# A change to a kernel

A Trainium2 kernel in raw Bass. Each change is traced through the code before it is run; then its result is given, and at the end why.

## The inputs

From the reference program:

~~~python
kernel_name = 'mk_gnn_resnorm_d2_gnn_r8_7e9587'
~~~

The reference program's inputs, by name, type and shape:

~~~text
x: float32 [12500, 96]
src: int32 [212500]
dst: int32 [212500]
edge_attr_96: float32 [212500, 96]
L0_gnn_W: float32 [96, 96]
L0_gnn_b: float32 [96]
L1_gnn_Wq: float32 [96, 96]
L1_gnn_bq: float32 [96]
L1_gnn_Wk: float32 [96, 96]
L1_gnn_bk: float32 [96]
L1_gnn_We: float32 [96, 96]
L1_gnn_be: float32 [96]
L1_gnn_Wv: float32 [96, 96]
L1_gnn_bv: float32 [96]
~~~

## The kernel

This version passes the check below. Parts that the changes do not touch are left out, as marked.

~~~python
from contextlib import ExitStack
import concourse.bass as bass
from concourse import mybir
from concourse.alu_op_type import AluOpType as ALU
FP32 = mybir.dt.float32
I32 = mybir.dt.int32
U16 = mybir.dt.uint16
BF16 = mybir.dt.bfloat16
ACT = mybir.ActivationFunctionType
AX = mybir.AxisListType
DVE_ENGINE = mybir.EngineType.DVE
PE_ENGINE = mybir.EngineType.PE
SP_ENGINE = mybir.EngineType.SP
P = 128
NODES, EDGES, D, HEADS = 12500, 212500, 96, 8
HD = D // HEADS
NT = -(-NODES // P)
ET = -(-EDGES // P)
LAST_ROWS = NODES - (NT - 1) * P
G = 4
RING = 4
BODY = G * RING
TURNS = -(-(ET + NT - 1) // BODY)
SCOLS = -(-((TURNS + 1) * BODY) // P)
# ... lines 25 to 33 stand in the diff
    with ctx:
        def sb(name, shape, dt=FP32):
            return ctx.enter_context(nc.sbuf_tensor(name, shape, dt))
        def ps(name, shape, dt=FP32):
            return ctx.enter_context(nc.psum_tensor(name, shape, dt))
        def sem(name):
            return ctx.enter_context(nc.semaphore(name))
        table0 = nc.dram_tensor("table0", (NT * P, W0), FP32, kind="Internal").ap()
        table1 = nc.dram_tensor("table1", (NT * P, 2 * D), FP32, kind="Internal").ap()
        steps_dram = nc.dram_tensor("steps_dram", (4, STEPS), I32, kind="Internal").ap()
        xs = sb("xs", [P, NT, D])
        sums = sb("sums", [P, NT * W0])
        qs = sb("qs", [P, NT * D])
        rows = sb("rows", [P, RING, G, W0])
        onehot = sb("onehot", [P, RING, G, P])
        score = sb("score", [P, G, HEADS])
        idx = sb("idx", [P, RING, G], I32)
        src_t = sb("src_t", [P, STEPS], U16)
        rel_t = sb("rel_t", [P, STEPS], BF16)
        step_tab = sb("step_tab", [4, STEPS], I32)
        iota_n = sb("iota_n", [P, P])
        ident = sb("ident", [P, P])
# ... lines 56 to 65 stand in the diff
            for c in shape:
                n *= c
            t = home[0:parts, used[0]:used[0] + n]
            used[0] += n
            if dt != FP32:
                t = t.bitcast(dt)
            if len(shape) == 2:
                t = t.rearrange("p (a b) -> p a b", b=shape[1])
            if len(shape) == 3:
                t = t.rearrange("p (a b c) -> p a b c", b=shape[1], c=shape[2])
            return t
        ids_g = carve(qs, [SCOLS, 2 * P], I32)
        rel_s = carve(qs, [SCOLS, P])
        src_s = carve(qs, [SCOLS, P])
        hit = carve(qs, [ET])
        small = carve(qs, [5, SCOLS])
        pack = carve(qs, [4, SCOLS])
        pack_i = carve(qs, [P], I32, 4 * SCOLS)
        step_i = carve(qs, [SCOLS], I32)
        iota_p = carve(qs, [P], I32)
        iota_s = carve(qs, [SCOLS], I32)
        assert used[0] <= NT * D
        last_i = rows[:, :, :, :].rearrange("p a b c -> p (a b c)")[:, 0:ET].bitcast(I32)
        end_step = onehot[:, :, :, :].rearrange("p a b c -> p (a b c)")[:, 0:ET]
        used[0] = NT * W1
        ea = carve(sums, [RING, G, P], parts=D + 1)
        onehot_t = carve(sums, [2, G, P])
        vals = carve(sums, [2, G, W1])
        prod = carve(sums, [G, D])
        iota_e = carve(sums, [ET], I32)
# ... lines 96 to 116 stand in the diff
        s_ids = sem("s_ids")
        s_tin = sem("s_tin")
        s_tps = sem("s_tps")
        s_tcp = sem("s_tcp")
        s_pack = sem("s_pack")
        s_tab = sem("s_tab")
# ... lines 123 to 224 stand in the diff
            pool.iota(iota_p, pattern=[[1, P]], base=0, channel_multiplier=0).then_inc(s_iota, 1)
            pool.iota(iota_s, pattern=[[P, SCOLS]], base=0, channel_multiplier=1).then_inc(s_iota, 1)
            pool.wait_ge(s_iota, 3)
            pool.memset(xt[D:D + 1, :, :], 1.0).then_inc(s_iota, 1)
            pool.wait_ge(s_iota, 4)
            pool.memset(ident[:, :], 1.0).then_inc(s_iota, 1)
# ... lines 231 to 244 stand in the diff
                    pool.nop(nofuse=True)
                    for u in range(G):
# ... lines 247 to 265 stand in the diff
                    pool.nop(nofuse=True)
                    for u in range(G):
# ... lines 268 to 273 stand in the diff
            for c in range(2 * SCOLS // 4 + 1):
                if c < 2 * SCOLS // 4:
                    pe.wait_ge(s_tin, 1 + (4 * c >= SCOLS))
                    if c:
                        pe.wait_ge(s_tcp, c)
                    for u in range(4):
                        n = 4 * c + u
                        m = rel_s[:, n, :] if n < SCOLS else src_s[:, n - SCOLS, :]
                        last = nc.tensor.transpose(ps_misc[:, u * P:(u + 1) * P], m, ident[:, :])
                    last.then_inc(s_tps, 1)
                else:
                    pe.wait_ge(s_tcp, c)
                    nc.tensor.transpose(ps_misc[0:4 * SCOLS, 0:P], pack[:, :, :].rearrange("p q j -> p (q j)"),
                                        ident[:, :]).then_inc(s_tps, 1)
            with pe.Fori(0, TURNS) as i:
                for r in range(RING):
                    pe.wait_ge(s_hot, i * RING + (r + 1))
                    pe.wait_ge(s_rows[r], i * (16 * G) + 16 * G)
                    for u in range(G):
# ... lines 293 to 323 stand in the diff
                    last = nc.tensor.transpose(ps_t[:, u, :], onehot[:, r, u, :], ident[:, :])
                last.then_inc(s_tr, 1)
                pe.wait_ge(s_ea[r], turn)
                for u in range(G):
                    last = nc.tensor.matmul(ps_e[r % 2][:, u * D:(u + 1) * D], ea[:, r, u, :], we_sb[:, :],
                                            start=True, stop=True)
                last.then_inc(s_eu, 1)
                offs = step_values(PE_ENGINE, 2, at, (NT - 1) * D)
                pe.wait_ge(s_trc, n)
                for u in range(G):
                    last = nc.tensor.matmul(ps_q[r % 2][:, u * D:(u + 1) * D], onehot_t[:, r % 2, u, :],
                                            qs[:, bass.ds(offs[u], D)], start=True, stop=True)
                last.then_inc(s_qe, 1)
            def sum_values(r, n):
                pe.wait_ge(s_vals, n)
                for u in range(G):
                    last = nc.tensor.matmul(ps_sum1[r % 2][:, u, :], onehot[:, r, u, :], vals[:, r % 2, u, :],
                                            start=True, stop=True)
                last.then_inc(s_sum1, 1)
            pe.wait_ge(s_tab, 32)
            pe.wait_ge(s_ones, 1)
            scores_ahead(0, 0, 1, 16 * G)
            for r in range(RING):
                if r:
                    sum_values(r - 1, r)
                scores_ahead((r + 1) * G, (r + 1) % RING, r + 2, 16 * G * (1 + (r == RING - 1)))
            with pe.Fori(1, TURNS) as i:
                for r in range(RING):
                    sum_values((r - 1) % RING, i * RING + r)
                    scores_ahead(i * BODY + (r + 1) * G, (r + 1) % RING, i * RING + (r + 2),
                                 i * (16 * G) + 16 * G * (1 + (r == RING - 1)))
            sum_values(RING - 1, TURNS * RING)
        @block.scalar
# ... lines 357 to 387 stand in the diff
            copy_onehot(0, 1)
            with act.Fori(0, TURNS) as i:
                for r in range(RING):
# ... lines 391 to 400 stand in the diff
            def link(ins):
                chain[0] += 1
                ins.then_inc(s_dve, 1)
                dve.wait_ge(s_dve, chain[0])
# ... lines 405 to 419 stand in the diff
            V.tensor_copy(step_i, pack[:, 3, :]).then_inc(s_step, 1)
            link(V.tensor_scalar(kc, kf, float(NT - 1), None, ALU.min))
            V.tensor_scalar(pack[:, 0, :], kc, float(W0), None, ALU.mult)
            V.tensor_scalar(pack[:, 1, :], kc, float(W1), None, ALU.mult)
# ... lines 424 to 435 stand in the diff
            last.then_inc(s_tin, 1)
            V.tensor_copy(src_s, ids_g[:, :, 0:P]).then_inc(s_tin, 1)
            for c in range(2 * SCOLS // 4):
                dve.wait_ge(s_tps, c + 1)
                for half in range(2):
                    n = 4 * c + 2 * half
                    t = rel_t if n < SCOLS else src_t
                    at = (n if n < SCOLS else n - SCOLS) * P
                    last = V.tensor_copy(t[:, at:at + 2 * P], ps_misc[:, half * 2 * P:(half + 1) * 2 * P])
# ... lines 445 to 454 stand in the diff
            def make_onehot(at, r, u, n, s):
                rel = rel_t[:, bass.ds(at, n)] if not isinstance(at, int) else rel_t[:, at:at + n]
                ins = V.tensor_tensor(onehot[:, r, u:u + n, :], iota_n[:, :].unsqueeze(1).to_broadcast([P, n, P]),
                                      rel.unsqueeze(2).to_broadcast([P, n, P]), ALU.is_equal)
                if s is not None:
                    ins.then_inc(s, 1)
            for r in range(RING):
# ... lines 462 to 470 stand in the diff
                    dve.wait_ge(s_sum, i * RING + (r + 1))
                    fill_slot(i * BODY + (BODY + r * G), r, s_slot)
                    for u in range(G):
                        dve.wait_ge(s_add, i * BODY + (r * G + u + 1))
                        acc = sums[:, bass.ds(offs[u], W0)]
# ... lines 476 to 512 stand in the diff
                    if u == 0:
                        dve.wait_ge(s_sum1, n)
                    dve.wait_ge(s_add1, done + (u + 1))
                    acc = sums[:, bass.ds(offs[u], W1)]
                    V.tensor_tensor(acc, acc, ps_sum1[r % 2][:, u, :], ALU.add).then_inc(s_add1, 1)
                return add
            def group(at, r, n, turn, before, mid):
                add = before or (lambda u: None)
                dve.wait_ge(s_rows1[r], turn)
                dve.wait_ge(s_qe, n)
                V.tensor_tensor(prod[:, :, :], rows[:, r, :, 0:D], ps_q[r % 2].rearrange("p (a b) -> p a b", b=D),
                                ALU.mult).then_inc(s_mid, 1)
                add(0)
                dve.wait_ge(s_mid, mid + 1)
                V.tensor_tensor(prod[:, :, :], prod[:, :, :], ps_e[r % 2].rearrange("p (a b) -> p a b", b=D),
                                ALU.mult).then_inc(s_mid, 1)
                add(1)
                dve.wait_ge(s_mid, mid + 2)
                V.tensor_reduce(score[:, :, :], prod[:, :, :].rearrange("p a (h d) -> p (a h) d", d=HD), AX.X,
                                ALU.add).then_inc(s_mid, 1)
                add(2)
                dve.wait_ge(s_mid, mid + 3)
                V.tensor_scalar(score[:, :, :], score[:, :, :], -CLIP, CLIP, ALU.max, ALU.min).then_inc(s_clip, 1)
                add(3)
                make_onehot(at + 2 * G, (r + 2) % RING, 0, G, s_hot1)
                dve.wait_ge(s_exp1, n)
                V.tensor_tensor(vals[:, r % 2, :, 0:D].rearrange("p a (h d) -> p a h d", d=HD),
                                rows[:, r, :, D:2 * D].rearrange("p a (h d) -> p a h d", d=HD),
                                vals[:, r % 2, :, D:W1].unsqueeze(3).to_broadcast([P, G, HEADS, HD]),
                                ALU.mult).then_inc(s_vals, 1)
                fill_slot(at + BODY, r, s_slot1)
# ... lines 544 to 549 left out
            with dve.Fori(1, TURNS) as i:
                for r in range(RING):
                    group(i * BODY + r * G, r, i * RING + (r + 1), i * (16 * G) + 16 * G,
                          add_sums(i * BODY + (r - 1) * G, (r - 1) % RING, i * RING + r, i * BODY + (r - 1) * G),
                          i * (3 * RING) + 3 * r)
            add = add_sums(TURNS * BODY - G, RING - 1, TURNS * RING, TURNS * BODY - G)
# ... lines 556 to 574 stand in the diff
    import concourse.bacc as bacc
    from concourse.bass_utils import run_bass_kernel_spmd
    x, src, dst, edge, w0, b0, wq, bq, wk, bk, we, be, wv, bv = (
        np.asarray(a) for a in (x, src, dst, edge_attr_96, L0_gnn_W, L0_gnn_b, L1_gnn_Wq, L1_gnn_bq, L1_gnn_Wk,
                                L1_gnn_bk, L1_gnn_We, L1_gnn_be, L1_gnn_Wv, L1_gnn_bv))
    x_pad = np.concatenate([x, np.zeros((NT * P - NODES, D), x.dtype)])
    src = np.concatenate([src, np.zeros(ET * P - EDGES, src.dtype)]).reshape(ET, P)
    dst = np.concatenate([dst, np.full(ET * P - EDGES, NT * P - 1, dst.dtype)]).reshape(ET, P)
    edge = np.concatenate([edge, np.zeros((ET * P - EDGES, D), edge.dtype)])
    arrays = {
        "in_x": x_pad,
        "in_ids": np.concatenate([src, dst], axis=1),
        "in_dst_last": dst[:, P - 1].reshape(1, ET),
        "in_edge_t": edge.reshape(ET, P, D).transpose(0, 2, 1),
        "in_w0": np.concatenate([w0, b0[None]]),
        "in_wqkv": np.concatenate([np.concatenate([wq, wk, wv], axis=1), np.concatenate([bq, bk, bv])[None]]),
        "in_we": np.concatenate([we, be[None]]),
# ... lines 592 to 596 left out
    out = nc.dram_tensor("out", (NODES, D), FP32, kind="ExternalOutput").ap()
    build(nc, *aps, out)
    return run_bass_kernel_spmd(nc, [arrays], core_ids=[0]).results[0]["out"]
~~~

## The check

Each version is built for the chip and then run in the instruction-level simulator with its race detector on. The run must end, and the outputs must be finite and agree with the reference within bounds. A version can fail by a data race, a semaphore race, a deadlock, NaN or inf, wrong values, a read of memory that it has not written, or a refusal by the build. The simulator fills memory that was never written with NaN and refuses most reads of bytes that still belong to an earlier tile.

## Change 1, to the kernel above

~~~diff
--- before.py
+++ after.py
@@ -25,9 +25,11 @@
 STEPS = SCOLS * P
 W0 = 2 * D
 W1 = D + HEADS
-PAIRS = NT // 2
+C = 7
+CHUNKS = NT // C
 BLOCKS = 7
 BT = NT // BLOCKS
+TINY = 1e-37
 EPS_MSG, EPS_LN, EPS_Z, CLIP = 1e-7, 1e-5, 1e-6, 5.0
 def build(nc, x, ids, dst_last, edge_t, w0, wqkv, we, out):
     ctx = ExitStack()
@@ -56,10 +58,15 @@
         w0_sb = sb("w0_sb", [D + 1, D])
         wqkv_sb = sb("wqkv_sb", [D + 1, 3 * D])
         we_sb = sb("we_sb", [D + 1, D])
-        xt = sb("xt", [D + 1, 2, P])
-        stage = sb("stage", [P, 2, D])
-        stat = sb("stat", [P, 2, NT])
-        gmax = sb("gmax", [P, 2])
+        xt = sb("xt", [D + 1, 2, C * P])
+        ys = sb("ys", [P, 2, C, D])
+        bn = sb("bn", [P, C, 6])
+        mv = sb("mv", [P, C, 2])
+        std = sb("std", [P, C])
+        scale = sb("scale", [P, 2, C, 2])
+        zr = sb("zr", [P, 2, C, HEADS])
+        xmax = sb("xmax", [P, BLOCKS])
+        gmax = sb("gmax", [P, 3])
         used = [0]
         def carve(home, shape, dt=FP32, parts=P):
             n = 1
@@ -96,21 +103,25 @@
         assert used[0] <= NT * W0
         sums0 = sums[:, :].rearrange("p (k c) -> p k c", c=W0)
         sums1 = sums[:, 0:NT * W1].rearrange("p (k c) -> p k c", c=W1)
-        kv_ring = rows[:, :, 0:2, :]
-        sq = sums0[:, :, 0:D]
-        sq1 = qs[:, :].rearrange("p (k c) -> p k c", c=D)
-        feat = sq1
-        ps_a = ps("ps_a", [P, 2, 2, 256])
-        ps_a2 = ps("ps_a2", [P, 2, 2, 256])
-        ps_sum0 = [ps_a, ps_a2]
-        ps_t = ps("ps_t", [P, G, P])
-        ps_x = [ps("ps_x0", [P, G, P]), ps("ps_x1", [P, G, P])]
-        ps_misc = ps("ps_misc", [P, 4 * P])
-        ps_e = [ps_a[:, 0].rearrange("p a b -> p (a b)")[:, 0:G * D], ps_a[:, 1].rearrange("p a b -> p (a b)")[:, 0:G * D]]
-        ps_q = [ps_a2[:, 0].rearrange("p a b -> p (a b)")[:, 0:G * D], ps_a2[:, 1].rearrange("p a b -> p (a b)")[:, 0:G * D]]
-        ps_sum1 = [ps_x[b][:, :, 0:W1] for b in range(2)]
-        s_in = sem("s_in")
-        s_x = sem("s_x")
+        kv_ring = rows[:, :, :, :].rearrange("p a b c -> p (a b c)")[:, 0:2 * C * 2 * D].rearrange(
+            "p (a k c) -> p a k c", a=2, c=2 * D)
+        feat = onehot[:, :, :, :].rearrange("p a b c -> p (a b c)")[:, 0:2 * C * D].rearrange(
+            "p (a k c) -> p a k c", a=2, c=D)
+        banks = ps("banks", [P, 8, 512])
+        flat = banks[:, :, :].rearrange("p a b -> p (a b)")
+        ps_sum0 = [banks[:, 2 * b:2 * b + 2, :].rearrange("p a (c d) -> p a c d", d=256) for b in range(2)]
+        ps_tr = flat[0:D, 0:C * P]
+        ps_qn = banks[:, 0:2, :]
+        ps_h = banks[:, 2:4, :]
+        ps_kv = banks[:, 4:8, :]
+        ps_e = [banks[:, b, 0:G * D] for b in range(2)]
+        ps_q = [banks[:, 2 + b, 0:G * D] for b in range(2)]
+        ps_t = banks[:, 4, :].rearrange("p (a b) -> p a b", b=P)
+        ps_sum1 = [banks[:, 5 + b, 0:G * W1].rearrange("p (a b) -> p a b", b=W1) for b in range(2)]
+        ps_misc = banks[:, 7, :]
+        s_last = sem("s_last")
+        s_x = [sem(f"s_xin{b}") for b in range(BLOCKS)]
+        s_w = sem("s_w")
         s_iota = sem("s_iota")
         s_dve = sem("s_dve")
         s_step = sem("s_step")
@@ -123,102 +134,125 @@
         s_gm = sem("s_gm")
         s_gall = sem("s_gall")
         s_gneg = sem("s_gneg")
+        s_m = sem("s_m")
         s_exp0 = sem("s_exp0")
         s_t0 = sem("s_t0")
-        s_t0w = sem("s_t0w")
+        s_t0w = [sem(f"s_t0w{b}") for b in range(BLOCKS)]
         s_slot = sem("s_slot")
         s_rows = [sem(f"s_rows{r}") for r in range(RING)]
         s_hot = sem("s_hot")
         s_sum = sem("s_sum")
+        s_add = sem("s_add")
+        s_fch = sem("s_fch")
         s_feat = sem("s_feat")
-        s_xps = sem("s_xps")
-        s_xt = sem("s_xt")
+        s_ftr = sem("s_ftr")
+        s_ft = sem("s_ft")
         s_h = sem("s_h")
-        s_res = sem("s_res")
-        s_cent = sem("s_cent")
-        s_sq = sem("s_sq")
+        s_y = sem("s_y")
+        s_bn = sem("s_bn")
+        s_ag = sem("s_ag")
         s_var = sem("s_var")
         s_std = sem("s_std")
+        s_rec = sem("s_rec")
+        s_scale = sem("s_scale")
         s_x1 = sem("s_x1")
-        s_fst = sem("s_fst")
-        s_yst = sem("s_yst")
-        s_yps = sem("s_yps")
+        s_xcp = sem("s_xcp")
+        s_ytr = sem("s_ytr")
         s_yt = sem("s_yt")
         s_qkv = sem("s_qkv")
         s_qcp = sem("s_qcp")
         s_kvcp = sem("s_kvcp")
         s_kvw = [sem(f"s_kvw{r}") for r in range(2)]
+        s_zero = sem("s_zero")
+        s_ones = sem("s_ones")
         s_slot1 = sem("s_slot1")
         s_rows1 = [sem(f"s_rows1_{r}") for r in range(RING)]
         s_ea = [sem(f"s_ea{r}") for r in range(RING)]
         s_hot1 = sem("s_hot1")
         s_tr = sem("s_tr")
-        s_ones = sem("s_ones")
         s_trc = sem("s_trc")
         s_eu = sem("s_eu")
         s_qe = sem("s_qe")
-        s_add = sem("s_add")
-        s_add1 = sem("s_add1")
         s_mid = sem("s_mid")
         s_clip = sem("s_clip")
         s_exp1 = sem("s_exp1")
         s_vals = sem("s_vals")
         s_sum1 = sem("s_sum1")
-        s_cent1 = sem("s_cent1")
-        s_sq1 = sem("s_sq1")
+        s_add1 = sem("s_add1")
+        s_zch = sem("s_zch")
+        s_out1 = sem("s_out1")
+        s_y1 = sem("s_y1")
+        s_bn1 = sem("s_bn1")
+        s_ag1 = sem("s_ag1")
         s_var1 = sem("s_var1")
         s_std1 = sem("s_std1")
-        s_y = sem("s_y")
-        s_out = sem("s_out")
+        s_rec1 = sem("s_rec1")
+        s_scale1 = sem("s_scale1")
+        s_y2 = sem("s_y2")
+        s_out = [sem(f"s_stored{b}") for b in range(2)]
         nodes = "(k p) c -> p k c"
         why = "the step table is clamped to the tiles when it is made"
         def step_values(engine, row, at, top):
             return nc.values_load_multi_w_load_instructions(
                 step_tab[row:row + 1, bass.ds(at, G)], engines=[engine], min_val=0, max_val=top,
                 skip_runtime_bounds_check_because=why)[1]
+        def chunk_loop(engine, part):
+            part(0, 0, 0, True, 0)
+            part(1, 1, 0, True, 1)
+            with engine.Fori(0, (CHUNKS - 2) // 2) as i:
+                for b in range(2):
+                    part(i * 2 + (2 + b), b, i + 1, True, 2)
+            part(CHUNKS, 0, CHUNKS // 2, False, 2)
+            part(CHUNKS + 1, 1, CHUNKS // 2, False, 3)
         block = ctx.enter_context(nc.Block())
         @block.sync
         def _(sp):
-            sp.dma_start(last_i, dst_last.to_broadcast([P, ET])).then_inc(s_in, 16)
-            sp.dma_start(xs[:, :, :], x.rearrange(nodes, p=P)).then_inc(s_x, 16)
-            sp.dma_start(w0_sb[:, :], w0).then_inc(s_in, 16)
-            sp.dma_start(wqkv_sb[:, :], wqkv).then_inc(s_in, 16)
-            sp.dma_start(we_sb[:, :], we).then_inc(s_in, 16)
+            sp.dma_start(last_i, dst_last.to_broadcast([P, ET])).then_inc(s_last, 16)
+            for b in range(BLOCKS):
+                sp.dma_start(xs[:, b * BT:(b + 1) * BT, :],
+                             x[b * BT * P:(b + 1) * BT * P].rearrange(nodes, p=P)).then_inc(s_x[b], 16)
+            sp.dma_start(w0_sb[:, :], w0).then_inc(s_w, 16)
+            sp.dma_start(wqkv_sb[:, :], wqkv).then_inc(s_w, 16)
+            sp.dma_start(we_sb[:, :], we).then_inc(s_w, 16)
+            for b in range(BLOCKS):
+                sp.wait_ge(s_t0, b + 1)
+                sp.dma_start(table0[b * BT * P:(b + 1) * BT * P].rearrange(nodes, p=P),
+                             sums0[:, b * BT:(b + 1) * BT]).then_inc(s_t0w[b], 16)
             sp.wait_ge(s_pack, 1)
             sp.dma_start(steps_dram.rearrange("q (j s) -> (q j) s", s=P), pack_i).then_inc(s_tab, 16)
             sp.wait_ge(s_tab, 16)
             sp.dma_start(step_tab[:, :], steps_dram).then_inc(s_tab, 16)
-            for b in range(BLOCKS):
-                sp.wait_ge(s_t0, b + 1)
-                sp.dma_start(table0[b * BT * P:(b + 1) * BT * P].rearrange(nodes, p=P),
-                             sums0[:, b * BT:(b + 1) * BT]).then_inc(s_t0w, 16)
-            sp.wait_ge(s_kvcp, 1)
-            sp.dma_start(table1[0:2 * P].rearrange(nodes, p=P), kv_ring[:, 0]).then_inc(s_kvw[0], 16)
-            with sp.Fori(0, (PAIRS - 1) // 2) as i:
+            with sp.Fori(0, CHUNKS // 2) as i:
                 for b in range(2):
-                    sp.wait_ge(s_kvcp, i * 2 + (2 + b))
-                    sp.dma_start(table1[bass.ds(i * (4 * P) + (2 + 2 * b) * P, 2 * P)].rearrange(nodes, p=P),
-                                 kv_ring[:, (1 + b) % 2]).then_inc(s_kvw[(1 + b) % 2], 16)
+                    sp.wait_ge(s_kvcp, i * 2 + (b + 1))
+                    sp.dma_start(table1[bass.ds(i * (2 * C * P) + b * C * P, C * P)].rearrange(nodes, p=P),
+                                 kv_ring[:, b]).then_inc(s_kvw[b], 16)
             def load_edges(at, r):
                 for u, tile in enumerate(step_values(SP_ENGINE, 3, at, ET - 1)):
                     sp.dma_start(ea[0:D, r, u, :],
                                  edge_t[bass.ds(tile, 1)].rearrange("a c e -> (a c) e")).then_inc(s_ea[r], 16)
-            sp.wait_ge(s_var, 1)
+            sp.wait_ge(s_ones, 1)
             for r in range(RING):
                 load_edges(r * G, r)
             with sp.Fori(0, TURNS) as i:
                 for r in range(RING):
                     sp.wait_ge(s_eu, i * RING + (r + 1))
                     load_edges(i * BODY + (BODY + r * G), r)
-            for b in range(BLOCKS):
-                sp.wait_ge(s_y, b + 1)
-                full = BT if b < BLOCKS - 1 else BT - 1
-                sp.dma_start(out[b * BT * P:(b * BT + full) * P].rearrange(nodes, p=P),
-                             xs[:, b * BT:b * BT + full]).then_inc(s_out, 16)
-            sp.dma_start(out[(NT - 1) * P:NODES], xs[0:LAST_ROWS, NT - 1]).then_inc(s_out, 16)
-            sp.wait_ge(s_out, 16 * (BLOCKS + 1))
             for r in range(RING):
                 sp.wait_ge(s_ea[r], 16 * G * (TURNS + 1))
+            with sp.Fori(0, CHUNKS // 2 - 1) as i:
+                for b in range(2):
+                    sp.wait_ge(s_y2, i * 2 + (b + 1))
+                    sp.dma_start(out[bass.ds(i * (2 * C * P) + b * C * P, C * P)].rearrange(nodes, p=P),
+                                 ys[:, b]).then_inc(s_out[b], 16)
+            at = (CHUNKS - 2) * C * P
+            sp.wait_ge(s_y2, CHUNKS - 1)
+            sp.dma_start(out[at:at + C * P].rearrange(nodes, p=P), ys[:, 0]).then_inc(s_out[0], 16)
+            sp.wait_ge(s_y2, CHUNKS)
+            sp.dma_start(out[at + C * P:(NT - 1) * P].rearrange(nodes, p=P), ys[:, 1, 0:C - 1]).then_inc(s_out[1], 16)
+            sp.dma_start(out[(NT - 1) * P:NODES], ys[0:LAST_ROWS, 1, C - 1]).then_inc(s_out[1], 16)
+            sp.wait_ge(s_out[0], 16 * CHUNKS // 2)
+            sp.wait_ge(s_out[1], 16 * (CHUNKS // 2 + 1))
         @block.gpsimd
         def _(pool):
             pool.iota(iota_e, pattern=[[1, ET]], base=0, channel_multiplier=0).then_inc(s_iota, 1)
@@ -231,14 +265,21 @@
             pool.wait_ge(s_iota, 5)
             pool.affine_select(out=ident[:, :], in_=ident[:, :], compare_op=ALU.is_equal, fill=0.0,
                                base=0, pattern=[[-1, P]], channel_multiplier=1).then_inc(s_iota, 1)
+            def messages(b):
+                pool.wait_ge(s_x[b], 16)
+                pool.tensor_scalar(sums0[:, b * BT:(b + 1) * BT, D:W0], xs[:, b * BT:(b + 1) * BT], 0.0, EPS_MSG,
+                                   ALU.max, ALU.add).then_inc(s_m, 1)
+            for b in range(BLOCKS):
+                messages(b)
+            pool.wait_ge(s_gm, 1)
+            pool.partition_all_reduce(gmax[:, 1:2], gmax[:, 0:1], P, bass.bass_isa.ReduceOp.max).then_inc(s_gall, 1)
             pool.wait_ge(s_step, 1)
             for j in range(SCOLS):
                 pool.indirect_dma_start(out=ids_g[:, j, :], out_offset=None, in_=ids,
                                         in_offset=bass.IndirectOffsetOnAxis(ap=step_i[:, j:j + 1], axis=0)
                                         ).then_inc(s_ids, 16)
-            pool.wait_ge(s_gm, 1)
-            pool.partition_all_reduce(gmax[:, 1:2], gmax[:, 0:1], P, bass.bass_isa.ReduceOp.max).then_inc(s_gall, 1)
-            pool.wait_ge(s_t0w, 16 * BLOCKS)
+            for b in range(BLOCKS):
+                pool.wait_ge(s_t0w[b], 16)
             with pool.Fori(0, TURNS) as i:
                 for r in range(RING):
                     pool.wait_ge(s_slot, i * RING + (r + 1))
@@ -247,19 +288,21 @@
                         pool.indirect_dma_start(out=rows[:, r, u, :], out_offset=None, in_=table0,
                                                 in_offset=bass.IndirectOffsetOnAxis(ap=idx[:, r, u:u + 1], axis=0)
                                                 ).then_inc(s_rows[r], 16)
-            def stage_features(t, s_ready, s_staged, s_used):
-                pool.wait_ge(s_ready, 1)
-                pool.tensor_copy(stage[:, :, :], t[:, 0:2, :]).then_inc(s_staged, 1)
-                with pool.Fori(1, PAIRS) as i:
-                    pool.wait_ge(s_used, i)
-                    pool.nop(nofuse=True)
-                    pool.tensor_copy(stage[:, :, :], t[:, bass.ds(i * 2, 2), :]).then_inc(s_staged, 1)
-            stage_features(feat, s_feat, s_fst, s_xps)
-            stage_features(xs, s_x1, s_yst, s_yps)
-            pool.wait_ge(s_kvw[0], 16 * ((PAIRS + 1) // 2))
-            pool.wait_ge(s_kvw[1], 16 * (PAIRS // 2))
-            pool.wait_ge(s_sq, 1)
+            def keep(c, b):
+                pool.wait_ge(s_x1, c + 1)
+                pool.nop(nofuse=True)
+                pool.tensor_copy(xs[:, bass.ds(c * C, C), :], ys[:, b]).then_inc(s_xcp, 1)
+            with pool.Fori(0, CHUNKS // 2 - 1) as i:
+                for b in range(2):
+                    keep(i * 2 + b, b)
+            pool.wait_ge(s_feat, CHUNKS)
+            pool.memset(sums[:, 0:NT * W1], 0.0).then_inc(s_zero, 1)
             pool.memset(ea[D:D + 1, :, :, :], 1.0).then_inc(s_ones, 1)
+            for b in range(2):
+                pool.wait_ge(s_x1, CHUNKS - 1 + b)
+                pool.tensor_copy(xs[:, (CHUNKS - 2 + b) * C:(CHUNKS - 1 + b) * C, :], ys[:, b]).then_inc(s_xcp, 1)
+            for b in range(2):
+                pool.wait_ge(s_kvw[b], 16 * (CHUNKS // 2))
             with pool.Fori(0, TURNS) as i:
                 for r in range(RING):
                     pool.wait_ge(s_slot1, i * RING + (r + 1))
@@ -268,6 +311,12 @@
                         pool.indirect_dma_start(out=rows[:, r, u, :], out_offset=None, in_=table1,
                                                 in_offset=bass.IndirectOffsetOnAxis(ap=idx[:, r, u:u + 1], axis=0)
                                                 ).then_inc(s_rows1[r], 16)
+            with pool.Fori(0, CHUNKS // 2) as i:
+                for b in range(2):
+                    pool.wait_ge(s_out1, i * 2 + (b + 1))
+                    pool.nop(nofuse=True)
+                    pool.tensor_tensor(ys[:, b], ys[:, b], xs[:, bass.ds(i * (2 * C) + b * C, C), :],
+                                       ALU.add).then_inc(s_y1, 1)
         @block.tensor
         def _(pe):
             pe.wait_ge(s_iota, 6)
@@ -293,31 +342,40 @@
                         last = nc.tensor.matmul(ps_sum0[r % 2][:, u // 2, u % 2, 0:W0], onehot[:, r, u, :],
                                                 rows[:, r, u, :], start=True, stop=True)
                     last.then_inc(s_sum, 1)
-            pe.wait_ge(s_feat, 1)
-            with pe.Fori(0, PAIRS) as i:
-                pe.wait_ge(s_fst, i + 1)
-                for u in range(2):
-                    last = nc.tensor.transpose(ps_misc[0:D, u * P:(u + 1) * P], stage[:, u, :], ident[:, :])
-                last.then_inc(s_xps, 1)
-                pe.wait_ge(s_xt, i + 1)
-                for u in range(2):
-                    last = nc.tensor.matmul(ps_x[0][:, u, 0:D], xt[:, u, :], w0_sb[:, :], start=True, stop=True)
-                last.then_inc(s_h, 1)
-                pe.wait_ge(s_res, i + 1)
-            pe.wait_ge(s_x1, 1)
-            with pe.Fori(0, PAIRS) as i:
-                pe.wait_ge(s_yst, i + 1)
-                for u in range(2):
-                    last = nc.tensor.transpose(ps_misc[0:D, u * P:(u + 1) * P], stage[:, u, :], ident[:, :])
-                last.then_inc(s_yps, 1)
-                pe.wait_ge(s_yt, i + 1)
-                for u in range(2):
-                    nc.tensor.matmul(ps_t[:, u, 0:D], xt[:, u, :], wqkv_sb[:, 0:D], start=True, stop=True)
-                    last = nc.tensor.matmul(ps_x[u][:, 0:2, :].rearrange("p a b -> p (a b)")[:, 0:2 * D],
-                                            xt[:, u, :], wqkv_sb[:, D:3 * D], start=True, stop=True)
-                last.then_inc(s_qkv, 1)
-                pe.wait_ge(s_qcp, i + 1)
-                pe.wait_ge(s_kvcp, i + 1)
+            def products(c, b, half, enters, behind):
+                if enters:
+                    pe.wait_ge(s_feat, c + 1)
+                    if behind >= 2:
+                        pe.wait_ge(s_qcp, c - 1)
+                    for u in range(C):
+                        last = nc.tensor.transpose(ps_tr[:, u * P:(u + 1) * P], feat[:, b, u, :], ident[:, :])
+                    last.then_inc(s_ftr, 1)
+                    pe.wait_ge(s_ft, c + 1)
+                    if behind >= 1:
+                        pe.wait_ge(s_y, c)
+                    for u in range(C):
+                        last = nc.tensor.matmul(ps_h[:, u // 4, (u % 4) * D:(u % 4 + 1) * D],
+                                                xt[:, 0, u * P:(u + 1) * P], w0_sb[:, :], start=True, stop=True)
+                    last.then_inc(s_h, 1)
+                if behind in (1, 2):
+                    pe.wait_ge(s_x1, c)
+                    if not enters:
+                        pe.wait_ge(s_qcp, c - 1)
+                    for u in range(C):
+                        last = nc.tensor.transpose(ps_tr[:, u * P:(u + 1) * P], ys[:, 1 - b, u, :], ident[:, :])
+                    last.then_inc(s_ytr, 1)
+                    pe.wait_ge(s_yt, c)
+                    if behind >= 2:
+                        pe.wait_ge(s_kvcp, c - 1)
+                    for u in range(C):
+                        node = xt[:, 1, u * P:(u + 1) * P]
+                        nc.tensor.matmul(ps_qn[:, u // 4, (u % 4) * D:(u % 4 + 1) * D], node, wqkv_sb[:, 0:D],
+                                         start=True, stop=True)
+                        last = nc.tensor.matmul(ps_kv[:, u // 2, (u % 2) * 2 * D:(u % 2 + 1) * 2 * D], node,
+                                                wqkv_sb[:, D:3 * D], start=True, stop=True)
+                    last.then_inc(s_qkv, 1)
+            pe.wait_ge(s_w, 48)
+            chunk_loop(pe, products)
             def scores_ahead(at, r, n, turn):
                 pe.wait_ge(s_hot1, n)
                 for u in range(G):
@@ -357,31 +415,32 @@
         def _(act):
             act.wait_ge(s_gneg, 1)
             for b in range(BLOCKS):
+                act.wait_ge(s_m, b + 1)
                 nc.scalar.activation(sums0[:, b * BT:(b + 1) * BT, 0:D], sums0[:, b * BT:(b + 1) * BT, D:W0],
-                                     ACT.Exp, bias=gmax[:, 0:1]).then_inc(s_exp0, 1)
-            with act.Fori(0, PAIRS) as i:
-                act.wait_ge(s_xps, i + 1)
-                nc.scalar.copy(xt[0:D, :, :].rearrange("p a b -> p (a b)"), ps_misc[0:D, 0:2 * P]).then_inc(s_xt, 1)
-            act.wait_ge(s_cent, 1)
-            nc.scalar.activation(sq, xs[:, :, :], ACT.Square).then_inc(s_sq, 1)
-            act.wait_ge(s_var, 1)
-            nc.scalar.activation(stat[:, 1, :], stat[:, 0, :], ACT.Sqrt).then_inc(s_std, 1)
-            def keys_values(i, b):
-                act.wait_ge(s_yps, i + 1)
-                nc.scalar.copy(xt[0:D, :, :].rearrange("p a b -> p (a b)"), ps_misc[0:D, 0:2 * P]).then_inc(s_yt, 1)
-                act.wait_ge(s_qkv, i + 1)
-                for u in range(2):
-                    last = nc.scalar.copy(kv_ring[:, b, u, :], ps_x[u][:, 0:2, :].rearrange("p a b -> p (a b)")[:, 0:2 * D])
-                last.then_inc(s_kvcp, 1)
-            keys_values(0, 0)
-            keys_values(1, 1)
-            def later(i, b, turn):
-                act.wait_ge(s_kvw[b], turn)
-                keys_values(i, b)
-            with act.Fori(1, (PAIRS - 1) // 2) as i:
-                for b in range(2):
-                    later(i * 2 + b, b, i * 16)
-            later(PAIRS - 1, 0, 16 * ((PAIRS - 1) // 2))
+                                     ACT.Exp, bias=gmax[:, 2:3]).then_inc(s_exp0, 1)
+            def chunk(c, b, half, enters, behind):
+                if behind in (1, 2):
+                    act.wait_ge(s_var, c)
+                    nc.scalar.activation(std[:, :], mv[:, :, 1], ACT.Sqrt).then_inc(s_std, 1)
+                if enters:
+                    act.wait_ge(s_ftr, c + 1)
+                    nc.scalar.copy(xt[0:D, 0, :], ps_tr).then_inc(s_ft, 1)
+                if behind in (1, 2):
+                    act.wait_ge(s_scale, c)
+                    for u in range(C):
+                        y = ys[:, 1 - b, u, :]
+                        last = nc.scalar.activation(y, y, ACT.Identity, bias=scale[:, 1 - b, u, 1:2],
+                                                    scale=scale[:, 1 - b, u, 0:1])
+                    last.then_inc(s_x1, 1)
+                    act.wait_ge(s_ytr, c)
+                    nc.scalar.copy(xt[0:D, 1, :], ps_tr).then_inc(s_yt, 1)
+                    act.wait_ge(s_qkv, c)
+                    kv = kv_ring[:, 1 - b]
+                    if behind == 2:
+                        act.wait_ge(s_kvw[b], half * 16)
+                    nc.scalar.copy(kv[:, 0:6, :].rearrange("p (a k) c -> p a (k c)", a=3), ps_kv[:, 0:3, 0:4 * D])
+                    nc.scalar.copy(kv[:, 6, :], ps_kv[:, 3, 0:2 * D]).then_inc(s_kvcp, 1)
+            chunk_loop(act, chunk)
             def copy_onehot(b, n):
                 act.wait_ge(s_tr, n)
                 nc.scalar.copy(onehot_t[:, b, :, :], ps_t[:, :, :]).then_inc(s_trc, 1)
@@ -391,10 +450,17 @@
                     copy_onehot((r + 1) % 2, i * RING + (r + 2))
                     act.wait_ge(s_clip, i * RING + (r + 1))
                     nc.scalar.activation(vals[:, r % 2, :, D:W1], score[:, :, :], ACT.Exp).then_inc(s_exp1, 1)
-            act.wait_ge(s_cent1, 1)
-            nc.scalar.activation(sq1, xs[:, :, :], ACT.Square).then_inc(s_sq1, 1)
-            act.wait_ge(s_var1, 1)
-            nc.scalar.activation(stat[:, 1, :], stat[:, 0, :], ACT.Sqrt).then_inc(s_std1, 1)
+            def norm(c, b):
+                act.wait_ge(s_var1, c + 1)
+                nc.scalar.activation(std[:, :], mv[:, :, 1], ACT.Sqrt).then_inc(s_std1, 1)
+                act.wait_ge(s_scale1, c + 1)
+                for u in range(C):
+                    y = ys[:, b, u, :]
+                    last = nc.scalar.activation(y, y, ACT.Identity, bias=scale[:, b, u, 1:2], scale=scale[:, b, u, 0:1])
+                last.then_inc(s_y2, 1)
+            with act.Fori(0, CHUNKS // 2) as i:
+                for b in range(2):
+                    norm(i * 2 + b, b)
         @block.vector
         def _(dve):
             chain = [0]
@@ -405,15 +471,33 @@
             V = nc.vector
             cnt, kf, pen, kc = small[:, 0, :], small[:, 1, :], small[:, 2, :], small[:, 3, :]
             stepf = small[:, 4, :]
-            dve.wait_ge(s_in, 64)
+            dve.wait_ge(s_last, 16)
             dve.wait_ge(s_iota, 6)
             link(V.tensor_scalar(last_i, last_i, 7, None, ALU.logical_shift_right))
             link(V.tensor_copy(end_step, iota_e))
             link(V.tensor_tensor(end_step, end_step, last_i, ALU.add))
             V.tensor_copy(iota_n[:, :], iota_p)
             link(V.tensor_copy(stepf, iota_s))
-            for j in range(SCOLS):
-                link(V.tensor_scalar(hit, end_step, stepf[:, j:j + 1], None, ALU.is_lt, ALU.add, accum_out=cnt[:, j:j + 1]))
+            def count_ended(j):
+                link(V.tensor_scalar(hit, end_step, stepf[:, j:j + 1], None, ALU.is_lt, ALU.add,
+                                     accum_out=cnt[:, j:j + 1]))
+            for j in range(4):
+                count_ended(j)
+            for b in range(BLOCKS):
+                dve.wait_ge(s_x[b], 16)
+                last = V.tensor_reduce(xmax[:, b:b + 1], xs[:, b * BT:(b + 1) * BT, :], AX.XY, ALU.max)
+                if b == 3:
+                    for j in range(4, 7):
+                        count_ended(j)
+            link(last)
+            V.tensor_reduce(gmax[:, 0:1], xmax[:, :], AX.X, ALU.max).then_inc(s_gm, 1)
+            for j in range(7, 10):
+                count_ended(j)
+            dve.wait_ge(s_gall, 1)
+            link(V.tensor_scalar(gmax[:, 1:2], gmax[:, 1:2], 0.0, EPS_MSG, ALU.max, ALU.add))
+            V.tensor_scalar(gmax[:, 2:3], gmax[:, 1:2], -1.0, None, ALU.mult).then_inc(s_gneg, 1)
+            for j in range(10, SCOLS):
+                count_ended(j)
             link(V.tensor_tensor(kf, stepf, cnt, ALU.subtract))
             link(V.tensor_scalar(pen, cnt, float(ET), 1.0e6, ALU.is_ge, ALU.mult))
             link(V.tensor_scalar(pack[:, 3, :], cnt, float(ET - 1), None, ALU.min))
@@ -424,12 +508,10 @@
             V.tensor_scalar(pack[:, 2, :], kc, float(D), None, ALU.mult)
             link(V.tensor_scalar(kf, kf, float(P), None, ALU.mult))
             link(V.tensor_tensor(kf, kf, pen, ALU.add))
-            dve.wait_ge(s_x, 16)
-            m = sums0[:, :, D:W0]
-            link(V.tensor_scalar(m, xs[:, :, :], 0.0, EPS_MSG, ALU.max, ALU.add))
-            V.tensor_reduce(gmax[:, 0:1], m, AX.XY, ALU.max).then_inc(s_gm, 1)
-            dve.wait_ge(s_gall, 1)
-            V.tensor_scalar(gmax[:, 0:1], gmax[:, 1:2], -1.0, None, ALU.mult).then_inc(s_gneg, 1)
+            for b in range(BLOCKS):
+                dve.wait_ge(s_exp0, b + 1)
+                t = sums0[:, b * BT:(b + 1) * BT]
+                V.tensor_tensor(t[:, :, D:W0], t[:, :, D:W0], t[:, :, 0:D], ALU.mult).then_inc(s_t0, 1)
             dve.wait_ge(s_ids, 16 * SCOLS)
             for j in range(SCOLS):
                 last = V.tensor_scalar(rel_s[:, j, :], ids_g[:, j, P:2 * P], kf[:, j:j + 1], None, ALU.subtract)
@@ -445,10 +527,6 @@
                 last.then_inc(s_tcp, 1)
             dve.wait_ge(s_tps, 2 * SCOLS // 4 + 1)
             V.tensor_copy(pack_i, ps_misc[0:4 * SCOLS, 0:P]).then_inc(s_pack, 1)
-            for b in range(BLOCKS):
-                dve.wait_ge(s_exp0, b + 1)
-                t = sums0[:, b * BT:(b + 1) * BT]
-                V.tensor_tensor(t[:, :, D:W0], t[:, :, D:W0], t[:, :, 0:D], ALU.mult).then_inc(s_t0, 1)
             def fill_slot(at, r, s):
                 V.tensor_copy(idx[:, r, :], src_t[:, bass.ds(at, G)] if not isinstance(at, int) else src_t[:, at:at + G]
                               ).then_inc(s, 1)
@@ -462,9 +540,11 @@
                 fill_slot(r * G, r, s_slot)
             for r in range(2):
                 make_onehot(r * G, r, 0, G, s_hot)
-            dve.wait_ge(s_t0w, 16 * BLOCKS)
+            for b in range(BLOCKS):
+                dve.wait_ge(s_t0w[b], 16)
+                last = V.memset(sums0[:, b * BT:(b + 1) * BT], 0.0)
+            last.then_inc(s_add, 1)
             dve.wait_ge(s_tab, 32)
-            V.memset(sums[:, :], 0.0).then_inc(s_add, 1)
             with dve.Fori(0, TURNS) as i:
                 for r in range(RING):
                     offs = step_values(DVE_ENGINE, 0, i * BODY + r * G, (NT - 1) * W0)
@@ -476,37 +556,75 @@
                         V.tensor_tensor(acc, acc, ps_sum0[r % 2][:, u // 2, u % 2, 0:W0], ALU.add).then_inc(s_add, 1)
                         make_onehot(i * BODY + ((r + 2) * G + u), (r + 2) % RING, u, 1, s_hot if u == G - 1 else None)
             dve.wait_ge(s_add, TURNS * BODY + 1)
-            f = feat
-            link(V.tensor_scalar(f, sums0[:, :, 0:D], 0.0, None, ALU.is_equal))
-            link(V.tensor_tensor(f, f, sums0[:, :, 0:D], ALU.add))
-            link(V.reciprocal(f, f))
-            link(V.tensor_tensor(f, f, sums0[:, :, D:W0], ALU.mult))
-            V.tensor_tensor(f, f, xs[:, :, :], ALU.add).then_inc(s_feat, 1)
-            with dve.Fori(0, PAIRS) as i:
-                dve.wait_ge(s_h, i + 1)
-                xv = xs[:, bass.ds(i * 2, 2), :]
-                V.tensor_tensor(xv, xv, ps_x[0][:, 0:2, 0:D], ALU.add).then_inc(s_res, 1)
-            dve.wait_ge(s_res, PAIRS)
-            def layer_norm(s_c, s_s, s_v, s_r, squares):
-                link(V.tensor_reduce(stat[:, 0, :], xs[:, :, :], AX.X, ALU.add))
-                link(V.tensor_scalar(stat[:, 0, :], stat[:, 0, :], 1.0 / D, None, ALU.mult))
-                V.tensor_tensor(xs[:, :, :], xs[:, :, :], stat[:, 0, :].unsqueeze(2).to_broadcast([P, NT, D]),
-                                ALU.subtract).then_inc(s_c, 1)
-                dve.wait_ge(s_s, 1)
-                link(V.tensor_reduce(stat[:, 0, :], squares, AX.X, ALU.add))
-                V.tensor_scalar(stat[:, 0, :], stat[:, 0, :], 1.0 / D, EPS_LN, ALU.mult, ALU.add).then_inc(s_v, 1)
-                dve.wait_ge(s_r, 1)
-                link(V.reciprocal(stat[:, 1, :], stat[:, 1, :]))
-            layer_norm(s_cent, s_sq, s_var, s_std, sq)
-            V.tensor_tensor(xs[:, :, :], xs[:, :, :], stat[:, 1, :].unsqueeze(2).to_broadcast([P, NT, D]),
-                            ALU.mult).then_inc(s_x1, 1)
-            V.memset(sums[:, 0:NT * W1], 0.0).then_inc(s_add1, 1)
-            with dve.Fori(0, PAIRS) as i:
-                dve.wait_ge(s_qkv, i + 1)
-                for u in range(2):
-                    last = V.tensor_scalar(qs[:, bass.ds(i * (2 * D) + u * D, D)], ps_t[:, u, 0:D],
-                                           float(HD) ** -0.5, None, ALU.mult)
-                last.then_inc(s_qcp, 1)
+            def statistics(b, c, s_in, s_bn, s_ag, s_var):
+                def stats():
+                    dve.wait_ge(s_in, c)
+                    for u in range(C):
+                        last = V.bn_stats(bn[:, u, :], ys[:, b, u, :])
+                    last.then_inc(s_bn, 1)
+                def aggregate():
+                    dve.wait_ge(s_bn, c)
+                    dve.nop(nofuse=True)
+                    for u in range(C):
+                        last = V.bn_aggr(mv[:, u, :], bn[:, u, :])
+                    last.then_inc(s_ag, 1)
+                def variance():
+                    dve.wait_ge(s_ag, c)
+                    V.tensor_scalar(mv[:, :, 1], mv[:, :, 1], EPS_LN, None, ALU.add).then_inc(s_var, 1)
+                return stats, aggregate, variance
+            def scales(b, c, s_std, s_rec, s_scale):
+                dve.wait_ge(s_std, c)
+                V.reciprocal(scale[:, b, :, 0], std[:, :]).then_inc(s_rec, 1)
+                dve.wait_ge(s_rec, c)
+                V.scalar_tensor_tensor(out=scale[:, b, :, 1], in0=mv[:, :, 0], scalar=-1.0, in1=scale[:, b, :, 0],
+                                       op0=ALU.mult, op1=ALU.mult).then_inc(s_scale, 1)
+            def nothing():
+                pass
+            def chunk(c, b, half, enters, behind):
+                if behind >= 2:
+                    dve.wait_ge(s_qkv, c - 1)
+                    at = (c - 2) * (C * D)
+                    q = ((lambda lo, n: qs[:, at + lo:at + lo + n]) if isinstance(c, int) else
+                         (lambda lo, n: qs[:, bass.ds(at + lo, n)]))
+                    V.tensor_scalar(q(0, 4 * D), ps_qn[:, 0, 0:4 * D], float(HD) ** -0.5, None, ALU.mult)
+                    V.tensor_scalar(q(4 * D, 3 * D), ps_qn[:, 1, 0:3 * D], float(HD) ** -0.5, None,
+                                    ALU.mult).then_inc(s_qcp, 1)
+                stats = aggregate = variance = nothing
+                if behind in (1, 2):
+                    dve.wait_ge(s_h, c)
+                    if behind == 2:
+                        dve.wait_ge(s_xcp, c - 1)
+                    at = c - 1
+                    for lo, hi in ((0, 4), (4, C)):
+                        last = V.tensor_tensor(ys[:, 1 - b, lo:hi, :], tiles(xs, at * C + lo, hi - lo),
+                                               ps_h[:, lo // 4, 0:(hi - lo) * D].rearrange("p (a b) -> p a b", b=D),
+                                               ALU.add)
+                    last.then_inc(s_y, 1)
+                    stats, aggregate, variance = statistics(1 - b, c, s_y, s_bn, s_ag, s_var)
+                f = feat[:, b]
+                if enters:
+                    n = c * 3
+                    t = tiles(sums0, c * C, C)
+                    V.tensor_scalar(f, t[:, :, 0:D], TINY, None, ALU.max).then_inc(s_fch, 1)
+                stats()
+                if enters:
+                    dve.wait_ge(s_fch, n + 1)
+                    V.reciprocal(f, f).then_inc(s_fch, 1)
+                aggregate()
+                if enters:
+                    dve.wait_ge(s_fch, n + 2)
+                    V.tensor_tensor(f, f, t[:, :, D:W0], ALU.mult).then_inc(s_fch, 1)
+                variance()
+                if enters:
+                    dve.wait_ge(s_fch, n + 3)
+                    V.tensor_tensor(f, f, tiles(xs, c * C, C), ALU.add).then_inc(s_feat, 1)
+                if behind in (1, 2):
+                    scales(1 - b, c, s_std, s_rec, s_scale)
+            def tiles(t, k, n):
+                return t[:, k:k + n, :] if isinstance(k, int) else t[:, bass.ds(k, n), :]
+            chunk_loop(dve, chunk)
+            V.memset(zr[:, :, :, :], 0.0).then_inc(s_add1, 1)
+            dve.wait_ge(s_zero, 1)
             def add_sums(at, r, n, done):
                 offs = step_values(DVE_ENGINE, 1, at, (NT - 1) * W1)
                 def add(u):
@@ -556,19 +674,30 @@
             for u in range(G):
                 add(u)
             dve.wait_ge(s_add1, TURNS * BODY + 1)
-            z = sums1[:, :, D:W1]
-            link(V.tensor_scalar(z, z, EPS_Z, None, ALU.add))
-            link(V.reciprocal(z, z))
-            for h in range(HEADS):
-                w = sums1[:, :, h * HD:(h + 1) * HD]
-                last = V.tensor_tensor(w, w, z[:, :, h:h + 1].to_broadcast([P, NT, HD]), ALU.mult)
-            link(last)
-            link(V.tensor_tensor(xs[:, :, :], xs[:, :, :], sums1[:, :, 0:D], ALU.add))
-            layer_norm(s_cent1, s_sq1, s_var1, s_std1, sq1)
-            for b in range(BLOCKS):
-                t = xs[:, b * BT:(b + 1) * BT]
-                V.tensor_tensor(t, t, stat[:, 1, b * BT:(b + 1) * BT].unsqueeze(2).to_broadcast([P, BT, D]),
-                                ALU.mult).then_inc(s_y, 1)
+            def end_chunk(c, b, half, enters, behind):
+                stats = aggregate = variance = nothing
+                if behind in (1, 2):
+                    stats, aggregate, variance = statistics(1 - b, c, s_y1, s_bn1, s_ag1, s_var1)
+                if enters:
+                    t = tiles(sums1, c * C, C)
+                    n = c * 2
+                    V.tensor_scalar(zr[:, b], t[:, :, D:W1], EPS_Z, None, ALU.add).then_inc(s_zch, 1)
+                stats()
+                if enters:
+                    dve.wait_ge(s_zch, n + 1)
+                    V.reciprocal(zr[:, b], zr[:, b]).then_inc(s_zch, 1)
+                aggregate()
+                if enters:
+                    dve.wait_ge(s_zch, n + 2)
+                    if behind == 2:
+                        dve.wait_ge(s_out[b], half * 16)
+                    V.tensor_tensor(ys[:, b].rearrange("p k (h d) -> p k h d", d=HD),
+                                    t[:, :, 0:D].rearrange("p k (h d) -> p k h d", d=HD),
+                                    zr[:, b].unsqueeze(3).to_broadcast([P, C, HEADS, HD]), ALU.mult).then_inc(s_out1, 1)
+                variance()
+                if behind in (1, 2):
+                    scales(1 - b, c, s_std1, s_rec1, s_scale1)
+            chunk_loop(dve, end_chunk)
 def kernel(x, src, dst, edge_attr_96, L0_gnn_W, L0_gnn_b, L1_gnn_Wq, L1_gnn_bq, L1_gnn_Wk, L1_gnn_bk,
            L1_gnn_We, L1_gnn_be, L1_gnn_Wv, L1_gnn_bv):
     import numpy as np
~~~

### Trace

1. The diff in order.
- Constants: C=7, CHUNKS=14, TINY.
- SBUF: xt grows to [97,2,896]; stage and stat go; ys, bn, mv, std, scale, zr, xmax and gmax[P,3] come.
- Views: kv_ring still in rows, as a larger flat view, feat now in onehot, all PSUM in one tensor `banks`.
- Semaphores: s_x and s_t0w become lists; many chunk semaphores are added.
- Sync: per-block loads of x, table0 stores moved earlier, chunked stores of table1 and out.
- Pool: `messages(b)`, `keep`, zeroing of sums, final residual add.
- PE: `products` by chunk. ACT: `chunk` and `norm`. DVE: per-block max, interleaved counts, `chunk`, `end_chunk`.

2. Sizes. NT=98, ET=1661, BT=14, TURNS=110, SCOLS=14. `chunk_loop` calls parts 0, 1, then i=0..5 gives 2..13, then 14 and 15. SBUF per partition: xs 37632 + sums 75264 + qs 37632 + rows 12288 + onehot 8192 + tables 14336 + xt 7168 + ys 5376 + the rest near 4000 is about 201,900 bytes, below about 208 KiB, with over 10 KiB spare. `banks` is 8 × 2 KiB, exactly PSUM.

3. Do matmul outputs cross banks? ps_tr: u=3 ends at 512, u=4 starts bank 1. ps_h: 4×96=384 in one bank. ps_kv: 2×192=384. Each stays inside one bank, and every matmul starts its own group, so no accumulation is lost.

4. Is kv_ring protected? ACT at c writes buffer 1-b but waits `s_kvw[b], half * 16`. c=2 writes buffer 1 for the first time and waits for chunk 0's store on s_kvw[0]=16. c=3 writes buffer 0 and waits s_kvw[1]=16; chunk 0's store was already waited for at c=2. c=14 writes buffer 1 (chunk 13), waits s_kvw[0]=112, its seventh store; chunk 11's store (s_kvw[1]=96) was waited for at c=13. The wait is stricter than needed, and safe.

5. Do transposes overwrite unread q? At c=2 PE waits `s_qcp, c - 1` = 1; DVE part 2 makes that before its s_feat. At c=14 it waits 13, made by DVE part 14. ps_h waits s_y c; ps_kv waits s_kvcp c-1. Inside the loop the bank reuse is ordered.

6. Leaving the loop: the removed PE block ended each trip with `pe.wait_ge(s_kvcp, i + 1)`. Now at c=14 PE waits s_kvcp 13, issues the kv matmuls into banks 4 to 7 and raises s_qkv to 14. Part 15 has behind=3, so PE does nothing. Then come `pe.wait_ge(s_tab, 32)`, `pe.wait_ge(s_ones, 1)` and, in scores_ahead, `pe.wait_ge(s_hot1, n)` before the transpose into `ps_t`, which is `banks[:, 4, :]`. ACT's last copy reads `ps_kv[:, 0:3, ...]`, banks 4 to 6, and raises s_kvcp to 14. Does any of those waits imply 14? s_tab belongs to the step table. Pool raises s_ones after s_feat 14, ahead of its s_kvw waits. s_hot1 comes from DVE after s_qkv 14 and s_zero; the printed DVE lines have no s_kvcp wait. Lines 544 to 549 are left out, so the first s_hot1 increment cannot be seen directly. On the printed lines this PE write and the ACT read of bank 4 are unordered; the Trainium skill says two engines on one bank and quadrant at once raise a collision.

7. Start of the kernel: the message step moved from DVE to Pool. Formerly DVE wrote `m = sums0[:, :, D:W0]` on its own queue, late. Pool now writes `sums0[:, b * BT:(b + 1) * BT, D:W0]` after only `pool.wait_ge(s_x[b], 16)`. What else lives in sums then? `used[0] = NT * W1` = 10192; ea takes 4·4·128=2048 (to 12240), onehot_t 1024 (13264), vals 832 (14096), prod 384 (14480), and `iota_e` 1661 (to 16141). So iota_e is columns 14480 to 16140 of sums.

8. Which message blocks hit it? A block is 14×192=2688 columns. Block 5 is 13440 to 16127, and its tiles' upper halves fall within iota_e: tile 75 covers 14400 to 14591, its upper half 14496 to 14591. Block 6 starts at 16128 and its first upper half begins at 16224, outside. So `messages(5)` overwrites parts of iota_e.

9. Who reads iota_e? DVE: `dve.wait_ge(s_last, 16)`, `dve.wait_ge(s_iota, 6)`, the linked shift, then `link(V.tensor_copy(end_step, iota_e))`. Is Pool held until that copy ends? After its affine_select raises s_iota to 6, Pool goes straight to messages(0) to (6), waiting only for x blocks. Its first wait on DVE work is `pool.wait_ge(s_gm, 1)`, after all seven. s_x[5] is raised by a DMA on the sync queue, issued after the s_last one; the Trainium skill states that completion is not FIFO per issuing engine, and neither DMA waits for DVE in any case. Hence the Pool write and the DVE read of the same bytes have no ordering path. Blocks 0 to 4 come first on Pool, so the copy may well win in time and values may stay right, but nothing enforces it.

10. Other new Pool and DVE work. `link(last)` after the maxima covers earlier reductions, since the DVE queue runs in order. gmax columns: 0 by DVE, 1 by Pool after s_gm, then DVE after s_gall, and ACT reads 2 after s_gneg. ACT waits s_m per block. `keep` reads ys after s_x1 and DVE rewrites ys after s_xcp c-1. The zeroing of sums follows s_feat 14, after the last sums0 read. These hold.

11. End phase: end_chunk waits `s_out[b], half * 16` at c=2 for chunk 0's store (16), and at c=13 for s_out[1]=96, six stores. Final counts: s_out[0] 7×16=112, s_out[1] 8×16=128; both waits match. No cycle appears.

12. Weighing. The iota_e overlap rests wholly on printed lines and holds whatever the schedule, as an absence of ordering. It comes in the first microseconds, ahead of the bank 4 reuse, which points the same way. No build refusal or deadlock was found. The forecast is a data race report, first on sums between Pool's messages and DVE's read of iota_e.

Verdict before the run: it fails with a data race (chance of passing: 5 in 100).

### Result

The version failed with a data race.

~~~text
RaceCondition: Single-core race (core 0)
WRITE(sums) without proper synchronization with prior op READ(sums) which is DVE instruction #2, but this WRITE is only synchronized with DVE instructions through #0.
Prior Instruction I-1642 : DVE TensorCopy wait:S[s_dve]>=1 out=[dt.float32@onehot_set:[[2048, 128], [1, 1661]]] in=[dt.int32@sums_set+14480:[[18816, 128], [1, 1661]]]  update:S[s_dve]++1
Current Instruction I-452 :  PL TensorScalarPtr wait:S[s_xin5]>=16 out=[dt.float32@sums_set+13536:[[18816, 128], [192, 14], [1, 96]]] in=[dt.float32@xs_set+6720:[[9408, 128], [1, 1344]], 0, 0.0000001] op0=AluOpType.max reverse0=False op1=AluOpType.add reverse1=False apply_transpose=False is_tensor_scalar_addr=False is_scalar_tensor_tensor=False is_tensor_tensor_scan=False negate_second_output=False  update:S[s_m]++1
~~~

## Trying a fix

Step 9 found it: Pool's I-452, `messages(5)`, overwrites `iota_e` unordered with DVE's I-1642, which raises `s_dve` to 2; Pool must wait for 2. The same slip recurs at step 6's bank 4 (`s_kvcp` 14); the final `keep` copy's own count (`s_xcp` 14) is unwaited.

~~~diff
--- before.py
+++ after.py
@@ -270,4 +270,5 @@
                 pool.tensor_scalar(sums0[:, b * BT:(b + 1) * BT, D:W0], xs[:, b * BT:(b + 1) * BT], 0.0, EPS_MSG,
                                    ALU.max, ALU.add).then_inc(s_m, 1)
+            pool.wait_ge(s_dve, 2)
             for b in range(BLOCKS):
                 messages(b)
@@ -304,4 +305,5 @@
             for b in range(2):
                 pool.wait_ge(s_kvw[b], 16 * (CHUNKS // 2))
+            pool.wait_ge(s_xcp, CHUNKS)
             with pool.Fori(0, TURNS) as i:
                 for r in range(RING):
@@ -377,4 +379,5 @@
             pe.wait_ge(s_w, 48)
             chunk_loop(pe, products)
+            pe.wait_ge(s_kvcp, CHUNKS)
             def scores_ahead(at, r, n, turn):
                 pe.wait_ge(s_hot1, n)
~~~

The copy of `iota_e` makes the second `s_dve` increment, and each later one follows a DVE wait on its predecessor, so the count is unambiguous. DVE needs only `s_last` and `s_iota` 6 to get there, so no cycle forms. `s_kvcp` and `s_xcp` both reach 14 without the waiting engines' later work. The main risk is another unordered reuse that the first stop hid, especially in the left-out lines. Chance of passing: 77 in 100.

The patched version failed with a data race.

~~~text
RaceCondition: Serialization hazard (Pool instruction with Q7 core 6 writing SBUF partitions 96-111 then Pool instruction with Q7 core 0 writing SBUF partitions 96-111): the earlier instruction is Pool instruction #1807 and engine Pool is only synchronized with Pool instructions through #1806 when the current instruction issues; two Q7 cores both reading, or both writing, the same 16 SBUF partitions at the same time can corrupt data and hang the Pool engine (seen on trn2 hardware). Make the Pool engine wait for the earlier instruction's completion before it issues the current one.
Earlier instruction:
I-617 :  PL Memset wait:S[s_feat]>=14 out=[dt.float32@sums_set:[[18816, 128], [1, 10192]]] mode=Const constant=0  update:S[s_zero]++1
Current instruction:
I-618 :  PL Memset out=[dt.float32@sums_set+1816528:[[18816, 1], [1, 2048]]] mode=Const constant=1065353216  update:S[s_ones]++1
~~~

### A second try, on top of the first

The first fault is gone and a second one that it hid now shows: the stop moved on from `messages(5)` to two Pool memsets issued after `s_feat` reaches 14. I-617 zeroes `sums` from partition 0, so its core 6 writes partitions 96-111. I-618 writes the ones row of `ea`, which starts at partition D = 96, so its core 0 writes there. The change put I-618 directly after I-617 with no wait, and Pool knows only #1806 complete, not #1807. Pool must wait for `s_zero` 1 between them. The same slip follows: the copy into `xs`, from partition 0, comes after the ones memset with only an `s_x1` wait, which does not imply `s_ones`. Pool must also wait for `s_ones` 1.

~~~diff
--- before.py
+++ after.py
@@ -299,5 +299,7 @@
             pool.wait_ge(s_feat, CHUNKS)
             pool.memset(sums[:, 0:NT * W1], 0.0).then_inc(s_zero, 1)
+            pool.wait_ge(s_zero, 1)
             pool.memset(ea[D:D + 1, :, :, :], 1.0).then_inc(s_ones, 1)
+            pool.wait_ge(s_ones, 1)
             for b in range(2):
                 pool.wait_ge(s_x1, CHUNKS - 1 + b)
~~~

Both waits name increments made by the memset just issued, so they always end and add no cycle. With them, no compute instruction counted from partition 96 is in flight beside one counted from partition 0; the earlier `xt` row already has such waits around it. The remaining Pool compute covers all 128 partitions. What lies after this point, the second layer and the chunked end, has not been reached yet, and it carries the remaining risk. Chance of passing: 82 in 100.

The patched version passed the check.

The pass confirms the cure of both reported faults. It does not prove the `s_kvcp`, `s_xcp` or `s_ones` wait alone, and the patched version was not run on a chip. The `s_dve` wait adds more order than needed: it holds blocks 0 to 4 as well, though only block 5 touches `iota_e`, so it gives up their overlap with DVE's first two instructions. The move of the messages to Pool stays.

## Why change 1 failed

Two engines that touch the same bytes, at least one of them writing, need a wait between them; the order of one queue does not reach the other. Before the change DVE wrote `m` itself, behind its own linked copy of `iota_e`.

On Pool, a queue is no barrier between Q7 cores either, as the Trainium skill's GPSIMD page states. The cores count from the operand's start partition, so a row that starts at 96 and a full tile give the same partitions to different cores. Before the change, the `s_kvw` waits stood ahead of the ones memset and implied that the earlier `stage` copies had ended.

A chip is exposed too (not run): the second message says that two such cores can corrupt data and hang the Pool engine. For the first fault, blocks 0 to 4 go first on Pool, but that does not order block 5 after DVE's copy.

The trace in hindsight. The forecast was right, and step 9 decided it, after steps 7 and 8 found the overlap.

Step 10's "These hold" is too broad. It checks the zeroing of `sums` against its readers, but not against the ones memset that follows it on Pool, where the second fault lay. Its `s_xcp` c-1 waits end at 13, so they leave out the last copy of `ys` into `xs`, which is written out after the loop that calls `keep`; DVE's later `s_y1` wait orders that copy before `ys` is rewritten.

Step 6 has a false detail: "ACT's last copy reads `ps_kv[:, 0:3, ...]`, banks 4 to 6, and raises s_kvcp to 14". The increment sits on the following copy, `ps_kv[:, 3, 0:2 * D]`, which reads bank 7. The bank 4 doubt survives, because the copy of banks 4 to 6 still precedes that increment. It leaned on left-out lines, and no run reported it; the patched version closes it with `pe.wait_ge(s_kvcp, CHUNKS)`.

Step 8's "its tiles' upper halves fall within iota_e" is too broad: it holds for tiles 75 to 83, while the upper halves of tiles 70 to 74 end at column 14399, below `iota_e`. The overlap it concludes stands.

Step 12's "first microseconds" is a guess at timing, and so is step 9's "may well win in time".

To carry over. When a write moves to another engine or to an earlier place, list every buffer carved from the same bytes and check that each earlier read or write of them is ordered before the moved write, since the waits ahead of it in the old queue may have been the only protection. On Pool, check also any two compute instructions that can be in flight together: where different start partitions give the same 16 partitions to different Q7 cores, both reading or both writing, a wait has to stand between them.
